# Self-attention projection, score and value scheduling around the first heads, and a split completion signal for the final residual add

A Trainium2 kernel in raw Bass, reviewed for correctness before it was run.

## The reference

~~~python
import numpy as np
import jax
import jax.numpy as jnp
def _softmax(x, axis=-1):
    return jax.nn.softmax(x, axis=axis)
def _gelu(x):
    return jax.nn.gelu(x, approximate=True)
def _silu(x):
    return jax.nn.silu(x)
def _sigmoid(x):
    return jax.nn.sigmoid(x)
def _layernorm(x, axis=-1, eps=1e-05):
    m = jnp.mean(x, axis=axis, keepdims=True)
    v = jnp.var(x, axis=axis, keepdims=True)
    return (x - m) / jnp.sqrt(v + eps)
def _scatter_add(tgt, idx, src, axis=0):
    return tgt.at[idx].add(src)
def _segment_sum(src, seg, n):
    return jax.ops.segment_sum(src, seg, n)
kernel_name = 'mk_perceiver_d1_seqx_r2_feef65'
def setup_inputs(seed: int=0):
    np.random.seed(seed)
    _w = jnp.asarray
    def _rec_inputs():
        import jax
        import jax.numpy as jnp
        _rk = jax.random.key(seed)
        x = -0.0003929 + 0.9999 * jax.random.normal(jax.random.fold_in(_rk, 1), (1, 256, 512), jnp.float32)
        _lenS = 256 - jax.random.randint(jax.random.fold_in(_rk, 7), (1,), 0, max(1, 256 // 4) + 1, jnp.int32)
        _lenS2 = 25088 - jax.random.randint(jax.random.fold_in(_rk, 8), (1,), 0, max(1, 25088 // 4) + 1, jnp.int32)
        _ctx_1024P = jax.random.normal(jax.random.fold_in(_rk, 11), (1, 16, 512), jnp.float32)
        _ctx_1024c = jax.random.dirichlet(jax.random.fold_in(_rk, 511), 0.3 * jnp.ones((16,), jnp.float32), (1, 25088))
        _ctx_1024t = jnp.einsum('bsk,bkd->bsd', _ctx_1024c, _ctx_1024P)
        _ctx_1024t = _ctx_1024t * jax.lax.rsqrt(jnp.mean(jnp.square(_ctx_1024t)) + 1e-12) * 0.953939
        ctx_1024 = 4.13588e-05 + 0.999923 * (_ctx_1024t + 0.3 * jax.random.normal(jax.random.fold_in(_rk, 611), (1, 25088, 512), jnp.float32))
        return (x, ctx_1024)
    x, ctx_1024 = _rec_inputs()
    def _L0_xattn_setup():
        import jax, jax.numpy as jnp
        import numpy as np
        H = 512
        B = 8
        L_CHAR = 1024
        L_SUB = 512
        def _linear(x, W, b):
            return jnp.einsum('blh,oh->blo', x, W) + b
        def _interp_linear(x, out_len):
            L_in = x.shape[1]
            pos = (jnp.arange(out_len, dtype=x.dtype) + 0.5) * (L_in / out_len) - 0.5
            pos = jnp.clip(pos, 0.0, L_in - 1)
            lo = jnp.floor(pos).astype(jnp.int32)
            hi = jnp.minimum(lo + 1, L_in - 1)
            w = (pos - lo.astype(x.dtype))[None, :, None]
            return x[:, lo] * (1 - w) + x[:, hi] * w
        key = jax.random.key(seed)
        ks = jax.random.split(key, 18)
        s = 0.02
        inp = {'char_emb': jax.random.normal(ks[0], (B, L_CHAR, H), jnp.float32), 'subword_emb': jax.random.normal(ks[1], (B, L_SUB, H), jnp.float32)}
        names = ['Wq_c', 'Wk_s', 'Wv_s', 'Wq_s', 'Wk_c', 'Wv_c']
        for i, n in enumerate(names):
            inp[n] = jax.random.normal(ks[2 + 2 * i], (H, H), jnp.float32) * s
            inp['b' + n[1:]] = jax.random.normal(ks[3 + 2 * i], (H,), jnp.float32) * s
        inp['Wg'] = jax.random.normal(ks[14], (H, 2 * H), jnp.float32) * s
        inp['bg'] = jax.random.normal(ks[15], (H,), jnp.float32) * s
        return inp
    _L0_xattn_all = _L0_xattn_setup()
    _L0_xattn_in = {k: v for k, v in _L0_xattn_all.items() if k in ('Wq_c', 'bq_c', 'Wk_s', 'bk_s', 'Wv_s', 'bv_s', 'Wq_s', 'bq_s', 'Wk_c', 'bk_c', 'Wv_c', 'bv_c', 'Wg', 'bg')}
    del _L0_xattn_all
    def _L0_attn_setup():
        import jax, jax.numpy as jnp
        import numpy as np
        D_MODEL, D_K, D_V, N_HEADS = (512, 64, 64, 16)
        BATCH, N_CTX = (2, 1024)
        def half_causal_allowed(n):
            i = jnp.arange(n)[:, None]
            j = jnp.arange(n)[None, :]
            top = (i < n // 2) & (j < n // 2)
            bot = (i >= n // 2) & (j <= i)
            return top | bot
        key = jax.random.key(seed)
        ks = jax.random.split(key, 8)
        s_in = 1.0 / np.sqrt(D_MODEL)
        s_out = 1.0 / np.sqrt(D_V * N_HEADS)
        return {'x': jax.random.normal(ks[0], (BATCH, N_CTX, D_MODEL), jnp.float32), 'Wq': jax.random.uniform(ks[1], (D_MODEL, D_K * N_HEADS), jnp.float32, -s_in, s_in), 'bq': jax.random.uniform(ks[2], (D_K * N_HEADS,), jnp.float32, -s_in, s_in), 'Wk': jax.random.uniform(ks[3], (D_MODEL, D_K * N_HEADS), jnp.float32, -s_in, s_in), 'bk': jax.random.uniform(ks[4], (D_K * N_HEADS,), jnp.float32, -s_in, s_in), 'Wv': jax.random.uniform(ks[5], (D_MODEL, D_V * N_HEADS), jnp.float32, -s_in, s_in), 'bv': jax.random.uniform(ks[6], (D_V * N_HEADS,), jnp.float32, -s_in, s_in), 'Wo': jax.random.uniform(ks[7], (D_V * N_HEADS, D_MODEL), jnp.float32, -s_out, s_out)}
    _L0_attn_all = _L0_attn_setup()
    _L0_attn_in = {k: v for k, v in _L0_attn_all.items() if k in ('Wq', 'bq', 'Wk', 'bk', 'Wv', 'bv', 'Wo')}
    del _L0_attn_all
    def _L0_ffn_setup():
        import jax, jax.numpy as jnp
        import numpy as np
        H = 512
        I = 1024
        E = 32
        B, S = (4, 1024)
        def _grouped_mm(a, w, group_sizes):
            return jax.lax.ragged_dot(a, w, group_sizes)
        def _swiglu(x, gw, uw, dw):
            return jax.nn.silu(x @ gw) * (x @ uw) @ dw
        key = jax.random.key(seed)
        ks = jax.random.split(key, 8)
        scale = 0.02
        inp = {'hidden_states': jax.random.normal(ks[0], (B, S, H), dtype=jnp.float32), 'gate_w': jax.random.normal(ks[1], (H, E), dtype=jnp.float32) * scale, 'shared_gate_w': jax.random.normal(ks[2], (H, I), dtype=jnp.float32) * scale, 'shared_up_w': jax.random.normal(ks[3], (H, I), dtype=jnp.float32) * scale, 'shared_down_w': jax.random.normal(ks[4], (I, H), dtype=jnp.float32) * scale, 'routed_gate_w': jax.random.normal(ks[5], (E, H, I), dtype=jnp.float32) * scale, 'routed_up_w': jax.random.normal(ks[6], (E, H, I), dtype=jnp.float32) * scale, 'routed_down_w': jax.random.normal(ks[7], (E, I, H), dtype=jnp.float32) * scale}
        return inp
    _L0_ffn_all = _L0_ffn_setup()
    _L0_ffn_in = {k: v for k, v in _L0_ffn_all.items() if k in ('gate_w', 'shared_gate_w', 'shared_up_w', 'shared_down_w', 'routed_gate_w', 'routed_up_w', 'routed_down_w')}
    del _L0_ffn_all
    return {'x': x, 'ctx_1024': ctx_1024, 'L0_xattn_Wq_c': _L0_xattn_in['Wq_c'], 'L0_xattn_bq_c': _L0_xattn_in['bq_c'], 'L0_xattn_Wk_s': _L0_xattn_in['Wk_s'], 'L0_xattn_bk_s': _L0_xattn_in['bk_s'], 'L0_xattn_Wv_s': _L0_xattn_in['Wv_s'], 'L0_xattn_bv_s': _L0_xattn_in['bv_s'], 'L0_xattn_Wq_s': _L0_xattn_in['Wq_s'], 'L0_xattn_bq_s': _L0_xattn_in['bq_s'], 'L0_xattn_Wk_c': _L0_xattn_in['Wk_c'], 'L0_xattn_bk_c': _L0_xattn_in['bk_c'], 'L0_xattn_Wv_c': _L0_xattn_in['Wv_c'], 'L0_xattn_bv_c': _L0_xattn_in['bv_c'], 'L0_xattn_Wg': _L0_xattn_in['Wg'], 'L0_xattn_bg': _L0_xattn_in['bg'], 'L0_attn_Wq': _L0_attn_in['Wq'], 'L0_attn_bq': _L0_attn_in['bq'], 'L0_attn_Wk': _L0_attn_in['Wk'], 'L0_attn_bk': _L0_attn_in['bk'], 'L0_attn_Wv': _L0_attn_in['Wv'], 'L0_attn_bv': _L0_attn_in['bv'], 'L0_attn_Wo': _L0_attn_in['Wo'], 'L0_ffn_gate_w': _L0_ffn_in['gate_w'], 'L0_ffn_shared_gate_w': _L0_ffn_in['shared_gate_w'], 'L0_ffn_shared_up_w': _L0_ffn_in['shared_up_w'], 'L0_ffn_shared_down_w': _L0_ffn_in['shared_down_w'], 'L0_ffn_routed_gate_w': _L0_ffn_in['routed_gate_w'], 'L0_ffn_routed_up_w': _L0_ffn_in['routed_up_w'], 'L0_ffn_routed_down_w': _L0_ffn_in['routed_down_w']}
def reference(x, ctx_1024, L0_xattn_Wq_c, L0_xattn_bq_c, L0_xattn_Wk_s, L0_xattn_bk_s, L0_xattn_Wv_s, L0_xattn_bv_s, L0_xattn_Wq_s, L0_xattn_bq_s, L0_xattn_Wk_c, L0_xattn_bk_c, L0_xattn_Wv_c, L0_xattn_bv_c, L0_xattn_Wg, L0_xattn_bg, L0_attn_Wq, L0_attn_bq, L0_attn_Wk, L0_attn_bk, L0_attn_Wv, L0_attn_bv, L0_attn_Wo, L0_ffn_gate_w, L0_ffn_shared_gate_w, L0_ffn_shared_up_w, L0_ffn_shared_down_w, L0_ffn_routed_gate_w, L0_ffn_routed_up_w, L0_ffn_routed_down_w):
    import jax
    import jax.numpy as jnp
    def _L0_xattn_ref(char_emb, subword_emb, Wq_c, bq_c, Wk_s, bk_s, Wv_s, bv_s, Wq_s, bq_s, Wk_c, bk_c, Wv_c, bv_c, Wg, bg):
        import jax, jax.numpy as jnp
        import numpy as np
        H = 512
        B = 8
        L_CHAR = 1024
        L_SUB = 512
        def _linear(x, W, b):
            return jnp.einsum('blh,oh->blo', x, W) + b
        def _interp_linear(x, out_len):
            L_in = x.shape[1]
            pos = (jnp.arange(out_len, dtype=x.dtype) + 0.5) * (L_in / out_len) - 0.5
            pos = jnp.clip(pos, 0.0, L_in - 1)
            lo = jnp.floor(pos).astype(jnp.int32)
            hi = jnp.minimum(lo + 1, L_in - 1)
            w = (pos - lo.astype(x.dtype))[None, :, None]
            return x[:, lo] * (1 - w) + x[:, hi] * w
        h = char_emb.shape[-1]
        scale = 1.0 / jnp.sqrt(jnp.asarray(h, char_emb.dtype))
        Q_char = _linear(char_emb, Wq_c, bq_c)
        K_sub = _linear(subword_emb, Wk_s, bk_s)
        V_sub = _linear(subword_emb, Wv_s, bv_s)
        scores = jnp.einsum('bqh,bkh->bqk', Q_char, K_sub) * scale
        char2sub = jnp.einsum('bqk,bkh->bqh', jax.nn.softmax(scores, axis=-1), V_sub)
        Q_sub = _linear(subword_emb, Wq_s, bq_s)
        K_char = _linear(char_emb, Wk_c, bk_c)
        V_char = _linear(char_emb, Wv_c, bv_c)
        scores2 = jnp.einsum('bqh,bkh->bqk', Q_sub, K_char) * scale
        sub2char = jnp.einsum('bqk,bkh->bqh', jax.nn.softmax(scores2, axis=-1), V_char)
        L_char = char_emb.shape[1]
        if sub2char.shape[1] != L_char:
            sub2char = _interp_linear(sub2char, L_char)
        gate_in = jnp.concatenate([char2sub, sub2char], axis=-1)
        gate = jax.nn.sigmoid(jnp.einsum('blh,oh->blo', gate_in, Wg) + bg)
        return gate * char2sub + (1 - gate) * sub2char
    def _L0_attn_ref(x, Wq, bq, Wk, bk, Wv, bv, Wo):
        import jax, jax.numpy as jnp
        import numpy as np
        D_MODEL, D_K, D_V, N_HEADS = (512, 64, 64, 16)
        BATCH, N_CTX = (2, 1024)
        def half_causal_allowed(n):
            i = jnp.arange(n)[:, None]
            j = jnp.arange(n)[None, :]
            top = (i < n // 2) & (j < n // 2)
            bot = (i >= n // 2) & (j <= i)
            return top | bot
        b, n, _ = x.shape
        h, dk, dv = (N_HEADS, D_K, D_V)
        q = (x @ Wq + bq).reshape(b, n, h, dk).transpose(0, 2, 1, 3)
        k = (x @ Wk + bk).reshape(b, n, h, dk).transpose(0, 2, 1, 3)
        v = (x @ Wv + bv).reshape(b, n, h, dv).transpose(0, 2, 1, 3)
        scores = jnp.einsum('bhqd,bhkd->bhqk', q / jnp.sqrt(jnp.float32(dk)), k)
        allowed = half_causal_allowed(n)
        scores = jnp.where(allowed, scores, -jnp.inf)
        attn = jax.nn.softmax(scores, axis=-1)
        out = jnp.einsum('bhqk,bhkd->bhqd', attn, v)
        out = out.transpose(0, 2, 1, 3).reshape(b, n, h * dv)
        return out @ Wo
    def _L0_ffn_ref(hidden_states, gate_w, shared_gate_w, shared_up_w, shared_down_w, routed_gate_w, routed_up_w, routed_down_w):
        import jax, jax.numpy as jnp
        import numpy as np
        H = 512
        I = 1024
        E = 32
        B, S = (4, 1024)
        def _grouped_mm(a, w, group_sizes):
            return jax.lax.ragged_dot(a, w, group_sizes)
        def _swiglu(x, gw, uw, dw):
            return jax.nn.silu(x @ gw) * (x @ uw) @ dw
        b, s, h = hidden_states.shape
        x = hidden_states.reshape(-1, h)
        shared_out = _swiglu(x, shared_gate_w, shared_up_w, shared_down_w)
        logits = x @ gate_w
        topk_ids = jnp.argmax(logits, axis=-1)
        topk_val = jnp.max(logits, axis=-1)
        scores = jax.nn.sigmoid(topk_val)[:, None]
        xs = x * scores
        tokens_per_expert = jnp.zeros((E,), jnp.int32).at[topk_ids].add(1)
        order = jnp.argsort(topk_ids)
        sorted_x = xs[order]
        g = _grouped_mm(sorted_x, routed_gate_w, tokens_per_expert)
        u = _grouped_mm(sorted_x, routed_up_w, tokens_per_expert)
        d = _grouped_mm(jax.nn.silu(g) * u, routed_down_w, tokens_per_expert)
        inv = jnp.argsort(order)
        routed_out = d[inv]
        return (shared_out + routed_out).reshape(b, s, h)
    x = x + _L0_xattn_ref(_layernorm(x, axis=-1), ctx_1024, L0_xattn_Wq_c, L0_xattn_bq_c, L0_xattn_Wk_s, L0_xattn_bk_s, L0_xattn_Wv_s, L0_xattn_bv_s, L0_xattn_Wq_s, L0_xattn_bq_s, L0_xattn_Wk_c, L0_xattn_bk_c, L0_xattn_Wv_c, L0_xattn_bv_c, L0_xattn_Wg, L0_xattn_bg)
    x = x + _L0_attn_ref(_layernorm(x, axis=-1), L0_attn_Wq, L0_attn_bq, L0_attn_Wk, L0_attn_bk, L0_attn_Wv, L0_attn_bv, L0_attn_Wo)
    x = x + _L0_ffn_ref(_layernorm(x, axis=-1), L0_ffn_gate_w, L0_ffn_shared_gate_w, L0_ffn_shared_up_w, L0_ffn_shared_down_w, L0_ffn_routed_gate_w, L0_ffn_routed_up_w, L0_ffn_routed_down_w)
    return x
_drawn_inputs = setup_inputs
def setup_inputs(seed=0):
    import zlib
    import numpy as np
    out = dict(_drawn_inputs(seed))
    spreads = {}
    factors = {'L0_xattn_Wq_c': 6.737,
     'L0_xattn_bq_c': 8.0,
     'L0_xattn_Wk_s': 6.923,
     'L0_xattn_bk_s': 8.0,
     'L0_xattn_bv_s': 4.925,
     'L0_xattn_Wq_s': 8.0,
     'L0_xattn_bq_s': 8.0,
     'L0_xattn_Wk_c': 8.0,
     'L0_xattn_bk_c': 8.0,
     'L0_xattn_Wv_c': 4.007,
     'L0_xattn_bv_c': 5.114,
     'L0_xattn_Wg': 8.0,
     'L0_xattn_bg': 8.0,
     'L0_attn_Wq': 5.31,
     'L0_attn_bq': 8.0,
     'L0_attn_Wk': 5.319,
     'L0_attn_bk': 8.0,
     'L0_attn_bv': 3.492}
    for name, (base, spread) in spreads.items():
        noise = np.random.default_rng([zlib.crc32(name.encode()), seed]).standard_normal(out[name].shape)
        drawn = base * np.exp(spread * noise) if base else spread * noise
        out[name] = jnp.asarray(drawn.astype(out[name].dtype))
    for name, factor in factors.items():
        out[name] = (out[name] * factor).astype(out[name].dtype)
    return out
~~~

## The kernel before

This version passed the check below.

Parts that the change does not touch are left out, as marked.

~~~python
import concourse.bass as bass
from concourse import mybir
from contextlib import ExitStack
F32 = mybir.dt.float32
F32R = mybir.dt.float32r
BF16 = mybir.dt.bfloat16
I32 = mybir.dt.int32
ACT = mybir.ActivationFunctionType
ALU = mybir.AluOpType
AX_X = mybir.AxisListType.X
P = 128
D = 512
NQ = 256
NK = 25088
HC = D // P
QT = NQ // P
BLK = 512
NB = NK // BLK
KT = BLK // P
NSEL = 2 * NQ
NH = 16
DK = 64
DA = NH * DK
AC = DA // P
HB = 3
E = 32
FI = 1024
IC = FI // P
GE = 8
SLOT = 32
OV = NQ // SLOT - 1
RING = 3
JG = P // SLOT
GW = FI // JG
XSCALE = float(D) ** -0.5
ASCALE = float(DK) ** -0.5
EPS = 1e-5
LOWEST = -3.0e38
MASKED = -1.0e30
assert NB * BLK == NK and NB % 2 == 1 and (E - 2) % RING == 0 and NSEL == HC * P
class Chain:
    def __init__(self, eng, sem):
        self.eng, self.sem, self.n, self.i, self.per = eng, sem, 0, None, 0
    def __call__(self, ins):
        self.n += 1
        ins.then_inc(self.sem, 1)
        self.eng.wait_ge(self.sem, self.n if self.i is None else self.i * self.per + self.n)
    def enter(self, i, per):
        self.i, self.per, self.mark = i, per, self.n
# ... lines 50 to 52 left out
def perceiver_layer(nc, a):
    with ExitStack() as ctx:
        LOW = 16512
        RINGB = 81888
        WB = D * FI * 4 // P
# ... lines 58 to 60 left out
        def place(name, shape, dt=F32):
            size = 4 if dt in (F32, F32R, I32) else 2
            for s in shape[1:]:
                size *= s
# ... lines 65 to 99 left out
        an = place("an", [P, QT, D])
        a_t = place("a_t", [P, HC, NQ])
        qpad = place("qpad", [P, AC, 2, NQ])
        k_t = place("k_t", [P, AC, NQ])
# ... lines 104 to 168 left out
        w_k = at("w_k", [P, HC, DA], F32, RINGB + (2 * 3 + 1) * WB)
        w_v = at("w_v", [P, HC, DA], F32, RINGB + (2 * 3 + 2) * WB)
        w_o = at("w_o", [P, AC, D], F32, RINGB + 2 * 3 * WB)
        o_t = at("o_t", [P, AC, NQ], F32, RINGB + (2 * 3 + 1) * WB)
        patt = at("patt", [P, HB, 384], F32, RINGB + (2 * 3 + 1) * WB + 8192)
        patt_t = at("patt_t", [P, 2, 384], F32, small)
        wg = [at(f"wg{k}", [P, HC, FI], F32, RINGB + 3 * k * WB) for k in range(RING)]
        wu = [at(f"wu{k}", [P, HC, FI], F32, RINGB + (3 * k + 1) * WB) for k in range(RING)]
        wd = [at(f"wd{k}", [P, IC, D], F32, RINGB + (3 * k + 2) * WB) for k in range(RING)]
        ps = ctx.enter_context(nc.psum_tensor("ps", [P, 8, 512], F32))
        def bank(k, n=1):
            return ps[:, k, :] if n == 1 else ps[:, k:k + n, :]
        b_qc, b_kc, b_ks, b_qs = cols[:, 0:4], cols[:, 4:8], cols[:, 8:12], cols[:, 12:16]
        b_q, b_k = cols[:, 16:24], cols[:, 24:32]
        r_vc, r_vs, r_g, r_v = rows[:, 0:D], rows[:, D:2 * D], rows[:, 2 * D:3 * D], rows[:, 3 * D:5 * D]
        names = """
        x_loaded0 x_loaded1 cols_loaded rows_loaded wqc_loaded wks_loaded wkc_loaded wqs_loaded wvc_loaded sel_loaded
        wg2_loaded wg1_loaded wvs_loaded nat_loaded0 nat_loaded1 ctt_loaded0 ctt_loaded1 watt_loaded wo_loaded
        gw_loaded0 gw_loaded1 gw_loaded2 uw_loaded0 uw_loaded1 uw_loaded2 dw_loaded0 dw_loaded1 dw_loaded2
        wr_loaded out_stored
        identb_made ident_made consts_made pool_step dve_step act_step
        var_ready sd_ready
        xn_ready ct_in_psum ct_ready0 ct_ready1 qc_in_psum qc_ready kc_in_psum kc_ready qk_in_psum cb_in_psum
        qhi_ready qlo_ready rep_ready bias2_in_psum bias2_ready kq_in_psum kq_ready vc_in_psum vc_ready
        sc2_in_psum sc2_taken neg2_ready p2_ready pavg_ready pavgt_in_psum pavgt_ready s2ct_in_psum s2ct_ready
        s2c_in_psum s2c_ready gate2_in_psum gate2_ready
        nat_hi_ready nat_lo_ready ctt_hi_ready ctt_lo_ready scores_ready bias_ready exp_ready alpha_ready
        pt_in_psum pt_hi_ready pt_lo_ready pv_in_psum acc_ready
        acct_in_psum acct_ready c2s_in_psum c2s_ready c2st_in_psum c2st_ready gate1_in_psum z_ready
        gate_ready an_ready at_in_psum at_ready0 at_ready1 qpad_zero qa_in_psum qa_evac_act qa_evac_dve ka_in_psum ka_ready
        va_in_psum va_ready
        as_in_psum abias_ready aexp_ready aprob_ready apt_in_psum apt_ready aot_in_psum aot_ready ao_in_psum
        y_ready yt_in_psum yt_ready logits_in_psum maxlog_ready token_scale_ready onehot_ready ranks_in_psum
        sh_gate_in_psum sh_up_in_psum sh_silu_ready sh_h_ready sh_down_done
        gsel_ready gather_in_psum gather_ready slotrep_ready slotrow_in_psum slotrow_ready
        xg_ready gate_done silu_ready up_done h_ready ht_in_psum ht_ready down_done d_ready scat_ready
        scatter_done overflow_known out_ready
        """.split()
        s = {n: ctx.enter_context(nc.semaphore(n)) for n in names}
        x_loaded = [s["x_loaded0"], s["x_loaded1"]]
        nat_loaded = [s["nat_loaded0"], s["nat_loaded1"]]
        ctt_loaded = [s["ctt_loaded0"], s["ctt_loaded1"]]
        gw_loaded = [s["gw_loaded0"], s["gw_loaded1"], s["gw_loaded2"]]
        uw_loaded = [s["uw_loaded0"], s["uw_loaded1"], s["uw_loaded2"]]
        dw_loaded = [s["dw_loaded0"], s["dw_loaded1"], s["dw_loaded2"]]
        def cell(k, n=1):
            return st[:, k:k + n]
        stats, mv, rstd = cell(0, 12), cell(12, 4), cell(16, 2)
        cb, mrun, nbias, dmax = cell(18, 2), [cell(20, 2), cell(22, 2)], [cell(24, 2), cell(26, 2)], cell(28, 2)
        bmax, alpha, rsum, lrun = cell(30, 2), [cell(32, 2), cell(34, 2)], [cell(36, 2), cell(38, 2)], cell(40, 2)
        lrec, max2, neg2, sum2, rec2 = cell(42, 2), cell(44, 4), cell(48, 4), cell(52, 4), cell(80, 4)
        amax, aneg, asum, arec = ([cell(k + 2 * m, 2) for m in range(HB)] for k in (60, 68, 84, 92))
        var, sd, newt = cell(76, 2), cell(78, 2), cell(58, 2)
        block = ctx.enter_context(nc.Block())
        head_bank = [6, 7, 2]
        def shared_bank(i):
            return i if i < 2 else 6 + i % 2
        places = [1, 2, 0]
        def chunks(w, n=P):
            return w.rearrange("(c p) n -> p c n", p=n)
        @block.sync
        def _(sp):
            for t in range(QT):
                sp.dma_start(x[:, t, :], a["x"].rearrange("a (t p) d -> p (a t) d", p=P)[:, t, :]).then_inc(x_loaded[t], 16)
            for dst, src, sem in ((w_qc, a["w_qc_t"], s["wqc_loaded"]), (w_kc, a["w_kc_t"], s["wkc_loaded"]),
                                  (w_ks, a["w_ks"], s["wks_loaded"]), (w_qs, a["w_qs"], s["wqs_loaded"])):
                sp.dma_start(dst[:, :, :], chunks(src)).then_inc(sem, 16)
                if dst is w_qc:
                    sp.dma_start(cols[:, :], a["bias_cols"]).then_inc(s["cols_loaded"], 16)
            sp.dma_start(rows[:, :], a["bias_rows"].partition_broadcast(P)).then_inc(s["rows_loaded"], 16)
            def load_block(b, par):
                first = b * BLK
                sp.dma_start(ctt[par][:, :, :], chunks(a["ctx_t"])[:, :, bass.ds(first, BLK)]).then_inc(ctt_loaded[par], 16)
# ... lines 242 to 257 left out
            sp.dma_start(w_gate1[:, :, :], chunks(a["w_g_t"][0:D, :])).then_inc(s["wg1_loaded"], 16)
            for b, dst, src in ((3, w_k, "w_k"), (4, w_v, "w_v"), (5, w_q, "w_q")):
                next_block(b, b % 2)
                sp.dma_start(dst[:, :, :], chunks(a[src])).then_inc(s["watt_loaded"], 16)
# ... lines 262 to 282 left out
            g2, u2, d2 = expert_weights(2)
            sp.wait_ge(s["va_in_psum"], 4)
            sp.dma_start(wd[2][:, :, :], d1).then_inc(dw_loaded[2], 16)
            sp.wait_ge(s["ao_in_psum"], 2)
# ... lines 287 to 325 left out
            with sp.Fori(2, (E - 2) // RING) as g:
                for k in range(RING):
                    next_expert(g * RING + 2 + k, places[k], done=g * RING + k)
            sp.wait_ge(s["overflow_known"], 1)
            more = sp.value_load(eo_i[0:1, 7:8], min_val=0, max_val=OV)
            with sp.If(more > 0):
# ... lines 332 to 338 left out
            for t in range(QT):
                sp.wait_ge(s["out_ready"], t + 1)
                sp.dma_start(a["out"].rearrange("a (t p) d -> p (a t) d", p=P)[:, t, :], x[:, t, :]).then_inc(s["out_stored"], 16)
            sp.wait_ge(s["out_stored"], 32)
# ... lines 343 to 368 left out
        def _(pe):
# ... lines 370 to 383 left out
            def project_tile(t, out, w, act, outs, sem=None, every=1):
                for o in outs:
                    for c in range(HC):
                        last = mm(out[:, o, t * P:(t + 1) * P], w[:, c, o * P:(o + 1) * P], act[:, c, t * P:(t + 1) * P],
                                  start=(c == 0), stop=(c == HC - 1))
                    if sem is not None and o % every == every - 1:
                        last.then_inc(sem, 1)
            def by_chunk(k, n=HC):
# ... lines 392 to 498 left out
            with pe.Fori(0, (NB - 1) // 2) as i:
                for par in (1, 0):
                    b = i * 2 + (1 if par else 2)
                    scores(b, par)
                    products(b - 1, 1 - par)
# ... lines 504 to 509 left out
            keep_warm(20, 2)
            pe.wait_ge(s["acct_ready"], 2)
            pe.wait_ge(s["wvs_loaded"], 16)
            for t in range(QT):
                for c in range(HC):
                    last = mm(ps[:, 2 + t, :], acc_t[:, c, t * P:(t + 1) * P], w_vs[:, c, :], start=(c == 0), stop=(c == HC - 1))
                last.then_inc(s["c2s_in_psum"], 1)
            for t in range(QT):
                pe.wait_ge(s["c2s_ready"], t + 1)
                for c in range(HC):
                    last = pe.transpose(ps[:, 4 + t, c * P:(c + 1) * P], c2s[:, t, c * P:(c + 1) * P], ident[:, :])
                last.then_inc(s["c2st_in_psum"], 1)
            pe.wait_ge(s["wg1_loaded"], 16)
            for t in range(QT):
                pe.wait_ge(s["c2st_ready"], t + 1)
                for c in range(HC):
                    last = mm(ps[:, 6 + t, :], c2s_t[:, c, t * P:(t + 1) * P], w_gate1[:, c, :], start=(c == 0), stop=(c == HC - 1))
                last.then_inc(s["gate1_in_psum"], 1)
            keep_warm(108, 0)
            transpose_tile(0, an, s["an_ready"], s["at_in_psum"])
            keep_warm(12, 2)
            pe.wait_ge(s["at_ready0"], 1)
            pe.wait_ge(s["watt_loaded"], 48)
            project_tile(0, by_chunk(2, AC), w_q, a_t, range(AC // 2))
            transpose_tile(1, an, s["an_ready"], s["at_in_psum"])
            project_tile(0, by_chunk(2, AC), w_q, a_t, range(AC // 2, AC))
            pe.wait_ge(s["at_ready1"], 1)
            project_tile(1, by_chunk(2, AC), w_q, a_t, range(AC), s["qa_in_psum"])
            k_bank = [6, 6, 7, 7, 0, 0, 1, 1]
            for o in range(AC):
                for c in range(HC):
                    last = mm(ps[:, k_bank[o], (o % 2) * NQ:(o % 2 + 1) * NQ], w_k[:, c, o * P:(o + 1) * P], a_t[:, c, :],
                              start=(c == 0), stop=(c == HC - 1))
                last.then_inc(s["ka_in_psum"], 1)
            pe.wait_ge(s["qa_evac_act"], AC)
            pe.wait_ge(s["qa_evac_dve"], AC)
            for t in range(QT):
                for n in range(2):
                    for c in range(HC):
                        last = mm(ps[:, 2 + 2 * t + n, :], a_t[:, c, t * P:(t + 1) * P], w_v[:, c, n * D:(n + 1) * D],
                                  start=(c == 0), stop=(c == HC - 1))
                    last.then_inc(s["va_in_psum"], 1)
            def head_scores(h):
                c, half, o = h // 2, h % 2, ps[:, head_bank[h % HB], :]
                if h >= HB:
                    pe.wait_ge(s["aexp_ready"], h - HB + 1)
                mm(o[:, 0:P], qpad[:, c, half, 0:P], k_t[:, c, 0:P], start=True, stop=True)
                mm(o[:, P:2 * P], qpad[:, c, half, P:2 * P], k_t[:, c, 0:P], start=True, stop=True)
                mm(o[:, 2 * P:3 * P], qpad[:, c, half, P:2 * P], k_t[:, c, P:2 * P], start=True, stop=False)
                mm(o[:, 2 * P:3 * P], identb[:, :], maskb[:, :], start=False, stop=True).then_inc(s["as_in_psum"], 1)
            def head_transposes(h):
                pe.wait_ge(s["aprob_ready"], h + 1)
                for k in range(3):
                    last = pe.transpose(ps[:, h % 2, k * P:(k + 1) * P], patt[:, h % HB, k * P:(k + 1) * P], ident[:, :])
                last.then_inc(s["apt_in_psum"], 1)
            def head_products(h):
                c, half = h // 2, h % 2
                pe.wait_ge(s["apt_ready"], h + 1)
                if half == 0 and c:
                    pe.wait_ge(s["aot_ready"], c)
                o = ps[DK * half:DK * (half + 1), 4, :]
                va0, va1 = (va[:, t, h * DK:(h + 1) * DK] for t in range(QT))
                mm(o[:, 0:P], va0, patt_t[:, h % 2, 0:P], start=True, stop=True)
                mm(o[:, P:NQ], va0, patt_t[:, h % 2, P:2 * P], start=True, stop=False)
                last = mm(o[:, P:NQ], va1, patt_t[:, h % 2, 2 * P:3 * P], start=False, stop=True)
                if half:
                    last.then_inc(s["aot_in_psum"], 1)
            def output_part(c, t):
                pe.wait_ge(s["aot_ready"], c + 1)
                last = mm(ps[:, 3 + 2 * t, :], o_t[:, c, t * P:(t + 1) * P], w_o[:, c, :], start=(c == 0), stop=(c == AC - 1))
                if c == AC - 1:
                    last.then_inc(s["ao_in_psum"], 1)
            pe.wait_ge(s["ka_ready"], AC)
            pe.wait_ge(s["va_ready"], 1)
            for h in range(HB - 1):
                head_scores(h)
            pe.wait_ge(s["va_ready"], 4)
            pe.wait_ge(s["wo_loaded"], 16)
            for h in range(NH):
                if h + HB - 1 < NH:
                    head_scores(h + HB - 1)
                head_transposes(h)
                if h:
                    head_products(h - 1)
                if h >= 3:
                    output_part((h - 3) // 2, (h - 3) % 2)
            output_part(AC - 2, 1)
            head_products(NH - 1)
            keep_warm(8, 6)
            for t in range(QT):
                output_part(AC - 1, t)
            keep_warm(70, 6)
            for t in range(QT):
                transpose_tile(t, y, s["y_ready"], s["yt_in_psum"])
            keep_warm(19, 7)
            pe.wait_ge(s["yt_ready"], 2)
            pe.wait_ge(s["wr_loaded"], 16)
            for t in range(QT):
                for c in range(HC):
                    last = mm(ps[:, 6, t * E:(t + 1) * E], y_t[:, c, t * P:(t + 1) * P], w_router[:, c, :],
                              start=(c == 0), stop=(c == HC - 1))
                    keep_warm(1, 7)
            last.then_inc(s["logits_in_psum"], 1)
            pe.wait_ge(gw_loaded[0], 16)
            def shared_chunk(i):
                gate, o = i < IC, i % IC
                if i == 3:
                    pe.wait_ge(s["slotrow_ready"], 1)
                if i >= 4 and i - 2 < IC:
                    pe.wait_ge(s["sh_silu_ready"], i - 1)
                if i - 2 >= IC:
                    pe.wait_ge(s["sh_h_ready"], i - 1 - IC)
                if i == IC:
                    pe.wait_ge(uw_loaded[0], 16)
                for c in range(HC):
                    last = mm(ps[:, shared_bank(i), 0:NQ], (wg if gate else wu)[0][:, c, o * P:(o + 1) * P], y_t[:, c, :],
                              start=(c == 0), stop=(c == HC - 1))
                last.then_inc(s["sh_gate_in_psum"] if gate else s["sh_up_in_psum"], 1)
            shared_chunk(0)
            pe.wait_ge(s["onehot_ready"], 1)
# ... lines 630 to 635 left out
            def tokens_to_slots(part):
                src_all = gsel_ov if part == E // GE else gsel[:, :, part * GE:(part + 1) * GE, :]
                pe.wait_ge(s["gsel_ready"], part + 1)
                for c in range(HC):
# ... lines 640 to 647 left out
            def expert(n, k, rnd, first=False, last_one=False, gate_w=None, shared=()):
                gate_w = wg[k] if gate_w is None else gate_w
                pe.wait_ge(s["xg_ready"], n + 1)
                pe.wait_ge(gw_loaded[k], rnd)
# ... lines 652 to 657 left out
                for c in range(HC):
                    for j in range(JG):
                        last = mm(ps[j * SLOT:(j + 1) * SLOT, 1, 0:GW], xg[:, c, :], wu[k][:, c, j * GW:(j + 1) * GW],
                                  start=(c == 0), stop=(c == HC - 1))
                last.then_inc(s["up_done"], 1)
                if first:
                    pe.wait_ge(s["slotrep_ready"], 1)
                    for t in range(QT):
                        last = pe.transpose(ps[:, 7, t * P:(t + 1) * P], slot_rep[:, t, :], ident[:, :])
                    last.then_inc(s["slotrow_in_psum"], 1)
                if shared:
                    shared_chunk(shared[0])
                pe.wait_ge(s["h_ready"], n + 1)
                for m in range(2):
                    last = pe.transpose(ps[:, 2, m * P:(m + 1) * P], hh[:, m * P:(m + 1) * P], ident[:, :])
                last.then_inc(s["ht_in_psum"], 1)
                if shared:
                    shared_chunk(shared[1])
                if last_one:
                    keep_warm(48, 6)
                pe.wait_ge(s["ht_ready"], n + 1)
                pe.wait_ge(dw_loaded[k], rnd)
                for m in range(2):
                    for j in range(JG):
                        last = mm(ps[j * SLOT:(j + 1) * SLOT, 3, :], hh_t[:, m, j * SLOT:(j + 1) * SLOT],
                                  wd[k][:, 2 * j + m, :], start=(m == 0), stop=(m == 1))
                last.then_inc(s["down_done"], 1)
                if shared:
                    shared_chunk(shared[2])
                if last_one:
                    keep_warm(20, 6)
                pe.wait_ge(s["d_ready"], n + 1)
                pe.wait_ge(s["scat_ready"], n + 1)
                for t in range(QT):
                    last = mm(ps[:, 4 + t, :], scat[:, t * P:(t + 1) * P], dd[:, :], start=first, stop=True,
                              skip_group_check=True)
                last.then_inc(s["scatter_done"], 1)
            expert(0, 1, 16, first=True, shared=(2, 3, 4))
            expert(1, 2, 16, shared=(5, 6, 7))
            expert(2, 1, 32, gate_w=wg_early, shared=(8, 9, 10))
            expert(3, 2, 32, shared=(11, 12, 13))
            shared_chunk(14)
            shared_chunk(15)
            pe.wait_ge(s["sh_h_ready"], IC)
            pe.wait_ge(dw_loaded[0], 16)
            for i in range(IC):
                for t in range(QT):
                    last = mm(ps[:, 4 + t, :], h_t[:, i, t * P:(t + 1) * P], wd[0][:, i, :], start=False, stop=True,
                              skip_group_check=True)
            last.then_inc(s["sh_down_done"], 1)
            for part in range(1, E // GE):
                tokens_to_slots(part)
            expert(4, 0, 32)
            with pe.Fori(1, (E - 2) // RING - 1) as g:
                for k in range(RING):
                    expert(g * RING + 2 + k, places[k], g * 16 + 32)
            for k in range(RING):
                expert(E - RING + k, places[k], 16 * ((E - 2) // RING + 1), last_one=(k == RING - 1))
            pe.wait_ge(s["overflow_known"], 1)
            more = pe.value_load(eo_i[0:1, 7:8], min_val=0, max_val=OV)
            with pe.If(more > 0):
                tokens_to_slots(E // GE)
                with pe.Fori(0, OV) as o:
                    expert(o + E, 0, o * 16 + 16 * ((E - 2) // RING + 2))
        @block.scalar
        def _(act):
            step = Chain(act, s["act_step"])
            def deviation(k, t0=0, t1=QT):
                act.wait_ge(s["var_ready"], k + 1)
                act.activation(sd[:, t0:t1], var[:, t0:t1], ACT.Sqrt).then_inc(s["sd_ready"], 1)
            def columns_hi(b, par, sixteens):
                act.wait_ge(ctt_loaded[par], sixteens)
                act.activation(ctt_hi[par][:, :, :], ctt[par][:, :, :], ACT.Copy).then_inc(s["ctt_hi_ready"], 1)
# ... lines 731 to 744 left out
            def two_blocks(i, last=False):
                for par in (1, 0):
                    b = i * 2 + (1 if par else 2)
                    probs_hi(b - 1)
                    rows_hi(b, par, i * 16 + (16 if par else 32))
                    if par or not last:
                        columns_hi(b + 1, 1 - par, i * 16 + 32)
# ... lines 752 to 794 left out
            act.wait_ge(s["at_in_psum"], 1)
            act.activation(a_t[:, :, 0:P], ps[:, 0, :].rearrange("p (c n) -> p c n", n=P), ACT.Copy).then_inc(s["at_ready0"], 1)
            act.wait_ge(s["qpad_zero"], 1)
            for o in range(AC):
# ... lines 799 to 806 left out
            for h in range(NH):
                act.wait_ge(s["abias_ready"], h + 1)
                o, m = ps[:, head_bank[h % HB], :], h % HB
                act.activation(patt[:, m, 0:P], o[:, 0:P], ACT.Exp, bias=aneg[m][:, 0:1], scale=ASCALE,
                               accum_out=asum[m][:, 0:1])
                act.activation(patt[:, m, P:3 * P], o[:, P:3 * P], ACT.Exp, bias=aneg[m][:, 1:2], scale=ASCALE,
                               accum_out=asum[m][:, 1:2]).then_inc(s["aexp_ready"], 1)
                if h >= 1:
                    act.wait_ge(s["apt_in_psum"], h)
                    act.activation(patt_t[:, (h - 1) % 2, :], ps[:, (h - 1) % 2, 0:3 * P], ACT.Copy).then_inc(s["apt_ready"], 1)
                if h >= 3 and h % 2:
                    pair_out((h - 3) // 2)
            act.wait_ge(s["apt_in_psum"], NH)
# ... lines 820 to 829 left out
            def slots_out(part):
                n = OV if part == E // GE else GE
                for c in range(HC):
                    act.wait_ge(s["gather_in_psum"], part * HC + c + 1)
# ... lines 834 to 863 left out
            for n in range(E - RING, E):
                expert(n, more=(n < E - 1))
            act.wait_ge(s["overflow_known"], 1)
            more = act.value_load(eo_i[0:1, 7:8], min_val=0, max_val=OV)
            with act.If(more > 0):
# ... lines 869 to 874 left out
        def _(dve):
# ... lines 876 to 979 left out
            def two_blocks(i, last=False):
                for par in (1, 0):
                    b = i * 2 + (1 if par else 2)
                    probs_lo(b - 1)
                    rows_lo(b, par)
                    dve.wait_ge(s["alpha_ready"], b)
                    block_max(b, par)
                    if par or not last:
                        columns_lo(b + 1, 1 - par)
                    accumulate(b - 1, 1 - par)
            with dve.Fori(0, (NB - 1) // 2 - 1) as i:
                step.enter(i, 8)
                two_blocks(i)
            step.leave((NB - 1) // 2 - 1)
            two_blocks((NB - 1) // 2 - 1, last=True)
            probs_lo(NB - 1)
            accumulate(NB - 1, 0)
            step(dve.reciprocal(lrec, lrun))
            dve.wait_ge(s["acct_in_psum"], 1)
            dve.tensor_copy(acc_t[:, 2:4, :], ps[:, 1, :].rearrange("p (c n) -> p c n", n=NQ)).then_inc(s["acct_ready"], 1)
            for t in range(QT):
                dve.wait_ge(s["c2s_in_psum"], t + 1)
                dve.scalar_tensor_tensor(c2s[:, t, :], ps[:, 2 + t, :], lrec[:, t:t + 1], r_vs, ALU.mult, ALU.add
                                         ).then_inc(s["c2s_ready"], 1)
            dve.wait_ge(s["c2st_in_psum"], QT)
            step(dve.tensor_tensor(x[:, :, :], x[:, :, :], s2c[:, :, :], ALU.add))
            step(dve.tensor_tensor(c2s[:, :, :], c2s[:, :, :], s2c[:, :, :], ALU.subtract))
            for t in range(QT):
                dve.wait_ge(s["gate1_in_psum"], t + 1)
                dve.tensor_tensor(gate[:, t, :], ps[:, 6 + t, :], gate2[:, t, :], ALU.add).then_inc(s["z_ready"], 1)
                dve.wait_ge(s["gate_ready"], t + 1)
                step(dve.tensor_tensor(c2s[:, t, :], c2s[:, t, :], gate[:, t, :], ALU.mult))
                step(dve.tensor_tensor(x[:, t, :], x[:, t, :], c2s[:, t, :], ALU.add))
                row_stats(t)
            layernorm(2, an, s["an_ready"])
            dve.wait_ge(s["at_in_psum"], 2)
            dve.tensor_copy(a_t[:, :, P:2 * P], ps[:, 1, :].rearrange("p (c n) -> p c n", n=P)).then_inc(s["at_ready1"], 1)
            k_bank = [6, 6, 7, 7, 0, 0, 1, 1]
            for o in range(AC):
                dve.wait_ge(s["ka_in_psum"], o // 2 * 2 + 2)
                dve.tensor_scalar(k_t[:, o, :], ps[:, k_bank[o], (o % 2) * NQ:(o % 2 + 1) * NQ], b_k[:, o:o + 1], None,
                                  ALU.add).then_inc(s["ka_ready"], 1)
            for n in range(4):
                dve.wait_ge(s["va_in_psum"], n + 1)
                dve.tensor_tensor(va[:, n // 2, (n % 2) * D:(n % 2 + 1) * D], ps[:, 2 + n, :], r_v[:, (n % 2) * D:(n % 2 + 1) * D],
                                  ALU.add).then_inc(s["va_ready"], 1)
            def head_max(h):
                m, o = h % HB, ps[:, head_bank[h % HB], :]
                dve.wait_ge(s["as_in_psum"], h + 1)
                dve.reduce_max(amax[m][:, 0:1], o[:, 0:P], AX_X)
                step(dve.reduce_max(amax[m][:, 1:2], o[:, P:3 * P], AX_X))
                dve.tensor_scalar(aneg[m], amax[m], -ASCALE, None, ALU.mult).then_inc(s["abias_ready"], 1)
            def head_norm(h):
                m = h % HB
                dve.wait_ge(s["aexp_ready"], h + 1)
                step(dve.reciprocal(arec[m], asum[m]))
                dve.tensor_scalar(patt[:, m, 0:P], patt[:, m, 0:P], arec[m][:, 0:1], None, ALU.mult)
                dve.tensor_scalar(patt[:, m, P:3 * P], patt[:, m, P:3 * P], arec[m][:, 1:2], None, ALU.mult
                                  ).then_inc(s["aprob_ready"], 1)
            for h in range(HB - 1):
                head_max(h)
            for h in range(NH):
                head_norm(h)
                if h + HB - 1 < NH:
                    head_max(h + HB - 1)
            for t in range(QT):
                dve.wait_ge(s["ao_in_psum"], t + 1)
                step(dve.tensor_tensor(x[:, t, :], x[:, t, :], ps[:, 3 + 2 * t, :], ALU.add))
                row_stats(t)
            layernorm(3, y, s["y_ready"])
            dve.wait_ge(s["yt_in_psum"], 2)
            dve.tensor_copy(y_t[:, :, P:2 * P], ps[:, 1, :].rearrange("p (c n) -> p c n", n=P)).then_inc(s["yt_ready"], 1)
            dve.wait_ge(s["logits_in_psum"], 1)
            step(dve.tensor_copy(logits[:, :, :], ps[:, 6, 0:QT * E].rearrange("p (t e) -> p t e", e=E)))
            dve.reduce_max(maxlog, logits[:, :, :], AX_X).then_inc(s["maxlog_ready"], 1)
            dve.wait_ge(s["maxlog_ready"], 1)
            wide = [P, QT, E]
            step(dve.tensor_tensor(onehot[:, :, :], logits[:, :, :], maxlog.unsqueeze(2).to_broadcast(wide), ALU.is_equal))
            step(dve.tensor_scalar(iota_m[:, :], iota32[:, :], float(-E), None, ALU.add))
            step(dve.tensor_tensor(logits[:, :, :], onehot[:, :, :], iota_m[:, :].unsqueeze(1).to_broadcast(wide), ALU.mult))
            step(dve.tensor_reduce(eidm, logits[:, :, :], axis=AX_X, op=ALU.min))
            dve.tensor_tensor(onehot[:, :, :], iota_m[:, :].unsqueeze(1).to_broadcast(wide),
                              eidm.unsqueeze(2).to_broadcast(wide), ALU.is_equal).then_inc(s["onehot_ready"], 1)
            dve.wait_ge(s["token_scale_ready"], 1)
            dve.wait_ge(s["onehot_ready"], 1)
            for t in range(QT):
                step(dve.tensor_scalar(y[:, t, :], y[:, t, :], tscale[:, t:t + 1], None, ALU.mult))
            dve.wait_ge(s["ranks_in_psum"], 1)
            step(dve.tensor_tensor(logits[:, :, :], ps[:, 6, 64:128].rearrange("p (t e) -> p t e", e=E), onehot[:, :, :], ALU.mult))
            step(dve.tensor_reduce(rank, logits[:, :, :], axis=AX_X, op=ALU.add))
            step(dve.tensor_tensor(rank_hot[:, :, :], iota32[:, :].unsqueeze(1).to_broadcast(wide),
                                   rank.unsqueeze(2).to_broadcast(wide), ALU.is_equal))
            def selection(part):
                for t in range(QT):
                    last = dve.tensor_tensor(gsel[:, t, part * GE:(part + 1) * GE, :],
                                             onehot[:, t, part * GE:(part + 1) * GE].unsqueeze(2).to_broadcast([P, GE, SLOT]),
                                             rank_hot[:, t, :].unsqueeze(1).to_broadcast([P, GE, SLOT]), ALU.mult)
# ... lines 1077 to 1125 left out
                dve.wait_ge(s["down_done"], n + 1)
                dve.tensor_copy(dd[:, :], ps[:, 3, :]).then_inc(s["d_ready"], 1)
                for i in shared[2:]:
                    shared_h(i)
            expert(0, first=True)
            expert(1)
            for part in range(1, E // GE):
                selection(part)
            expert(2, shared=(0, 1, 2))
            expert(3, shared=(3, 4, 5))
            shared_h(6)
            shared_h(7)
            cmp_oe = cmp[:, :, :].rearrange("p e r -> p (e r)").rearrange("p (r e) -> p r e", e=E)
            oe = [P, OV, E]
            step(dve.tensor_tensor(cmp_oe, upto.unsqueeze(1).to_broadcast(oe), iota32[:, 0:OV].unsqueeze(2).to_broadcast(oe), ALU.is_le))
            step(dve.tensor_reduce(eo[:, 0:OV], cmp_oe, axis=AX_X, op=ALU.add))
            step(dve.tensor_scalar(eo[:, 0:OV], eo[:, 0:OV], float(E - 1), None, ALU.min))
            step(dve.tensor_copy(eo[:, OV:OV + 1], upto[:, E - 1:E]))
            dve.tensor_copy(eo_i[:, :], eo).then_inc(s["overflow_known"], 1)
            step(dve.tensor_tensor(tsel, iota32[:, 0:OV].unsqueeze(1).to_broadcast(tw), tile_no.unsqueeze(2).to_broadcast(tw), ALU.is_equal))
            step(dve.tensor_tensor(tsel, tsel, is_more.unsqueeze(2).to_broadcast(tw), ALU.mult))
            step(dve.tensor_tensor(rank_hot[:, :, :], iota32[:, :].unsqueeze(1).to_broadcast(wide),
                                   rem.unsqueeze(2).to_broadcast(wide), ALU.is_equal))
            for t in range(QT):
                last = dve.tensor_tensor(gsel_ov[:, t, :, :], tsel[:, t, :].unsqueeze(2).to_broadcast([P, OV, SLOT]),
                                         rank_hot[:, t, :].unsqueeze(1).to_broadcast([P, OV, SLOT]), ALU.mult)
            last.then_inc(s["gsel_ready"], 1)
            expert(4)
            with dve.Fori(1, (E - 2) // RING) as g:
                for k in range(RING):
                    expert(g * RING + 2 + k)
            more = dve.value_load(eo_i[0:1, 7:8], min_val=0, max_val=OV)
            with dve.If(more > 0):
                with dve.Fori(0, OV) as o:
                    expert(o + E)
                dve.wait_ge(s["scatter_done"], E + OV)
            dve.wait_ge(s["scatter_done"], E)
            for t in range(QT):
                dve.tensor_tensor(x[:, t, :], x[:, t, :], ps[:, 4 + t, :], ALU.add).then_inc(s["out_ready"], 1)
def kernel(**inputs):
    import numpy as np
    import concourse.bacc as bacc
    from concourse.bass_utils import run_bass_kernel_spmd
    g = {k: np.asarray(v) for k, v in inputs.items()}
    ctx = g["ctx_1024"].reshape(NK, D)
    def cut(b):
        return b.reshape(-1, P).T
    gap = NK // NQ
    near = np.concatenate([ctx[gap // 2 - 1::gap], ctx[gap // 2::gap]])
    arrays = dict(
        x=g["x"], ctx_rows=ctx, ctx_t=ctx.T, sel_t=near.T,
        w_qc_t=g["L0_xattn_Wq_c"].T, w_kc_t=g["L0_xattn_Wk_c"].T, w_vc_t=g["L0_xattn_Wv_c"].T,
        w_vs_t=g["L0_xattn_Wv_s"].T, w_g_t=g["L0_xattn_Wg"].T, w_ks=g["L0_xattn_Wk_s"], w_qs=g["L0_xattn_Wq_s"],
        bias_cols=np.concatenate([cut(g[n]) for n in ("L0_xattn_bq_c", "L0_xattn_bk_c", "L0_xattn_bk_s", "L0_xattn_bq_s",
                                                      "L0_attn_bq", "L0_attn_bk")], axis=1),
        bias_rows=np.concatenate([g[n] for n in ("L0_xattn_bv_c", "L0_xattn_bv_s", "L0_xattn_bg", "L0_attn_bv")]),
        w_q=g["L0_attn_Wq"], w_k=g["L0_attn_Wk"], w_v=g["L0_attn_Wv"], w_o=g["L0_attn_Wo"],
        w_router=g["L0_ffn_gate_w"], s_gate=g["L0_ffn_shared_gate_w"], s_up=g["L0_ffn_shared_up_w"],
        s_down=g["L0_ffn_shared_down_w"], r_gate=g["L0_ffn_routed_gate_w"], r_up=g["L0_ffn_routed_up_w"],
        r_down=g["L0_ffn_routed_down_w"])
    arrays = {k: np.ascontiguousarray(v) for k, v in arrays.items()}
    nc = bacc.Bacc("TRN2", target_bir_lowering=False, num_devices=1)
    aps = {k: nc.dram_tensor(f"in_{k}", v.shape, mybir.dt.from_np(v.dtype), kind="ExternalInput").ap()
           for k, v in arrays.items()}
    aps["out"] = nc.dram_tensor("out", (1, NQ, D), F32, kind="ExternalOutput").ap()
    perceiver_layer(nc, aps)
    result = run_bass_kernel_spmd(nc, [{f"in_{k}": v for k, v in arrays.items()}], core_ids=[0])
    return result.results[0]["out"]
~~~

## The change

The change overlaps the start of the self-attention heads with the value projection. TensorE projects one value quarter, issues the first head scores as soon as the keys are evacuated, and then projects the other three quarters, while VectorE takes the first two row maxima before it evacuates those quarters. At the end of the layer, a new semaphore `sums0_done` marks the last expert's scatter into bank 4. The first half of the residual add and its store can then start while the second half is still accumulating.

~~~diff
--- before.py
+++ after.py
@@ -201,9 +201,9 @@
         y_ready yt_in_psum yt_ready logits_in_psum maxlog_ready token_scale_ready onehot_ready ranks_in_psum
         sh_gate_in_psum sh_up_in_psum sh_silu_ready sh_h_ready sh_down_done
         gsel_ready gather_in_psum gather_ready slotrep_ready slotrow_in_psum slotrow_ready
         xg_ready gate_done silu_ready up_done h_ready ht_in_psum ht_ready down_done d_ready scat_ready
-        scatter_done overflow_known out_ready
+        scatter_done sums0_done overflow_known out_ready
         """.split()
         s = {n: ctx.enter_context(nc.semaphore(n)) for n in names}
         x_loaded = [s["x_loaded0"], s["x_loaded1"]]
         nat_loaded = [s["nat_loaded0"], s["nat_loaded1"]]
@@ -542,14 +542,14 @@
                               start=(c == 0), stop=(c == HC - 1))
                 last.then_inc(s["ka_in_psum"], 1)
             pe.wait_ge(s["qa_evac_act"], AC)
             pe.wait_ge(s["qa_evac_dve"], AC)
-            for t in range(QT):
-                for n in range(2):
-                    for c in range(HC):
-                        last = mm(ps[:, 2 + 2 * t + n, :], a_t[:, c, t * P:(t + 1) * P], w_v[:, c, n * D:(n + 1) * D],
-                                  start=(c == 0), stop=(c == HC - 1))
-                    last.then_inc(s["va_in_psum"], 1)
+            def values(n):
+                t, h = n // 2, n % 2
+                for c in range(HC):
+                    last = mm(ps[:, 2 + n, :], a_t[:, c, t * P:(t + 1) * P], w_v[:, c, h * D:(h + 1) * D],
+                              start=(c == 0), stop=(c == HC - 1))
+                last.then_inc(s["va_in_psum"], 1)
             def head_scores(h):
                 c, half, o = h // 2, h % 2, ps[:, head_bank[h % HB], :]
                 if h >= HB:
                     pe.wait_ge(s["aexp_ready"], h - HB + 1)
@@ -578,12 +578,16 @@
                 pe.wait_ge(s["aot_ready"], c + 1)
                 last = mm(ps[:, 3 + 2 * t, :], o_t[:, c, t * P:(t + 1) * P], w_o[:, c, :], start=(c == 0), stop=(c == AC - 1))
                 if c == AC - 1:
                     last.then_inc(s["ao_in_psum"], 1)
+            values(0)
             pe.wait_ge(s["ka_ready"], AC)
+            head_scores(0)
+            head_scores(1)
+            for n in range(1, 4):
+                values(n)
             pe.wait_ge(s["va_ready"], 1)
-            for h in range(HB - 1):
-                head_scores(h)
+            head_scores(2)
             pe.wait_ge(s["va_ready"], 4)
             pe.wait_ge(s["wo_loaded"], 16)
             for h in range(NH):
                 if h + HB - 1 < NH:
@@ -690,8 +694,10 @@
                 pe.wait_ge(s["scat_ready"], n + 1)
                 for t in range(QT):
                     last = mm(ps[:, 4 + t, :], scat[:, t * P:(t + 1) * P], dd[:, :], start=first, stop=True,
                               skip_group_check=True)
+                    if last_one and t == 0:
+                        last.then_inc(s["sums0_done"], 1)
                 last.then_inc(s["scatter_done"], 1)
             expert(0, 1, 16, first=True, shared=(2, 3, 4))
             expert(1, 2, 16, shared=(5, 6, 7))
             expert(2, 1, 32, gate_w=wg_early, shared=(8, 9, 10))
@@ -1018,9 +1024,9 @@
             for o in range(AC):
                 dve.wait_ge(s["ka_in_psum"], o // 2 * 2 + 2)
                 dve.tensor_scalar(k_t[:, o, :], ps[:, k_bank[o], (o % 2) * NQ:(o % 2 + 1) * NQ], b_k[:, o:o + 1], None,
                                   ALU.add).then_inc(s["ka_ready"], 1)
-            for n in range(4):
+            def values_out(n):
                 dve.wait_ge(s["va_in_psum"], n + 1)
                 dve.tensor_tensor(va[:, n // 2, (n % 2) * D:(n % 2 + 1) * D], ps[:, 2 + n, :], r_v[:, (n % 2) * D:(n % 2 + 1) * D],
                                   ALU.add).then_inc(s["va_ready"], 1)
             def head_max(h):
@@ -1035,10 +1041,13 @@
                 step(dve.reciprocal(arec[m], asum[m]))
                 dve.tensor_scalar(patt[:, m, 0:P], patt[:, m, 0:P], arec[m][:, 0:1], None, ALU.mult)
                 dve.tensor_scalar(patt[:, m, P:3 * P], patt[:, m, P:3 * P], arec[m][:, 1:2], None, ALU.mult
                                   ).then_inc(s["aprob_ready"], 1)
-            for h in range(HB - 1):
-                head_max(h)
+            values_out(0)
+            head_max(0)
+            head_max(1)
+            for n in range(1, 4):
+                values_out(n)
             for h in range(NH):
                 head_norm(h)
                 if h + HB - 1 < NH:
                     head_max(h + HB - 1)
@@ -1158,10 +1167,10 @@
             with dve.If(more > 0):
                 with dve.Fori(0, OV) as o:
                     expert(o + E)
                 dve.wait_ge(s["scatter_done"], E + OV)
-            dve.wait_ge(s["scatter_done"], E)
-            for t in range(QT):
+            for t in range(QT):
+                dve.wait_ge(s["scatter_done"] if t else s["sums0_done"], E if t else 1)
                 dve.tensor_tensor(x[:, t, :], x[:, t, :], ps[:, 4 + t, :], ALU.add).then_inc(s["out_ready"], 1)
 def kernel(**inputs):
     import numpy as np
     import concourse.bacc as bacc
~~~

## The check

The check is the build for the chip, then a run in the instruction-level simulator with its race detector on. The run must end, and the outputs must be finite and agree with the reference within bounds. The ways it can end:

A. it passes
B. a data race: two accesses to the same memory (SBUF, PSUM or DRAM) that nothing orders, a PSUM bank conflict among them
C. a semaphore race: a wait that different increments can meet, or an increment or clear that is not ordered with a wait and can change what the wait sees
D. deadlock or hang: instructions wait on each other for ever, whether the build finds the cycle, the simulator stops, or the run times out
E. NaN or inf turns up in an output or on the way
F. wrong values: finite, but they differ from the reference by more than the check allows
G. a read of memory that was never written or still holds another tile's data, or an access out of bounds
H. the build refuses the kernel: no space, an operand or instruction that the hardware rules do not allow, or a check of the builder such as low-precision accumulation
I. the chip stops the program with an error

## The review, before the run

**Head scores, counted call by call (least trust).** `HB = 3`, so the old prologue `for h in range(HB - 1)` issued heads 0 and 1. The loop's `head_scores(h + HB - 1)` then issued heads 2 to 15, which made 16 calls. The new prologue issues heads 0 and 1 and adds `head_scores(2)` after `va_ready` 1. The loop is untouched and at h = 0 it issues `head_scores(2)` again. That makes 17 calls and 17 increments of `as_in_psum`.

- Bank 2 is `head_bank[2]`. The first call raises `as_in_psum` to 3. VectorE's `head_max(2)` waits `as_in_psum` >= 3 and then reads `ps[:, 2, 0:384]`.
- The second call rewrites the same columns with `start=True`. Its guard `if h >= HB` does not apply at h = 2. The only waits before it are `va_ready` 4 and `wo_loaded` 16, and neither depends on `head_max(2)`. Nothing orders this write with VectorE's read of bank 2.
- The overlap in time is plausible. After `va_ready` reaches 4, TensorE starts the rewrite. VectorE needs only a reciprocal and two `tensor_scalar` instructions of `head_norm(0)` before `head_max(2)`, because `as_in_psum` may already be 3. The Trainium skill's PSUM page says a TensorE write beside another engine's access to one bank and quadrant is an error and is not arbitrated.
- Every later count is off by one. `head_max(3)` waits for 4, which the duplicate supplies, while `head_scores(3)` raises the count to 5. VectorE may therefore read bank 6 before or during head 3's write. The same holds through head 15, which waits for 16 while its own increment is the 17th.

Rewriting bank 2 gives the same final bytes, but the mask is added last, so a reader can see unmasked scores. Wrong values are possible, but the unordered accesses come first.

**Semaphore race.** Only TensorE increments `as_in_psum`, in order, so the increment that meets each wait is determined. It is the wrong increment, but not an ambiguous one.

**Value projection.** `2 + n` equals the old `2 + 2 * t + n`, and the weight slices match. Banks 2 to 5 are free after `qa_evac_act` and `qa_evac_dve`. The first `head_scores(2)` follows `va_ready` 1, so bank 2 has been evacuated by then. Banks 3 to 5 are reused only after `va_ready` 4. Safe.

**Early heads 0 and 1.** Banks 6 and 7 held key outputs, and `ka_ready` AC covers them. `patt` lies over the upper part of `w_k`. Its first write follows `abias_ready`, which follows `as_in_psum` 1, and that comes after all key matmuls on TensorE. Safe.

**Weight reuse.** `w_v` shares its place with `wd[2]`. The load still waits `va_in_psum` 4, which is now raised by `values(3)`. Safe.

**Deadlock.** TensorE's `values(0)` needs nothing new. VectorE finishes the keys, then `values_out(0)`, then two maxima. TensorE issues both score sets before it waits on any `va_ready`. There is no cycle, and extra increments cannot starve a `wait_ge`.

**Step chain.** `head_max` and `values_out` move within VectorE's own program order, so the `dve_step` counts follow emission order. Safe.

**Final add.** `last_one` is true for one expert, so `sums0_done` is incremented once, on the last bank 4 matmul of round E - 1. VectorE reads bank 4 after that, while TensorE may write only bank 5. Bank 5 still waits `scatter_done` E. With overflow, VectorE first waits `E + OV`, so both banks are final. Safe.

**Build.** There is one more semaphore, about 146 names against the 256 on the core, of which some are reserved. Shapes and dtypes are unchanged.

Chances: A 2%, B 92%, C 2%, D 1%, E 0.5%, F 1.5%, G 0.3%, H 0.4%, I 0.3%.

Forecast: B.

## The result

The version failed with a data race.

~~~text
PsumBankConflict: PSUM bank conflict (core 0): DVE READ(ps) and the earlier PE WRITE(ps) both use PSUM bank 2, partitions 0-31, and nothing orders them: the earlier instruction is PE instruction #3381 and engine DVE is only synchronized with PE instructions through #3377. Two engines may not access one 2048-byte PSUM bank within the same 32-partition quadrant at the same time, reads included and whether or not their bytes overlap (here partitions 0-127 on PE and 0-127 on DVE): the bank is one single-ported RAM per partition and the hardware does not arbitrate. On trn2 the NEFF runs to completion and NRT reports TRAINIUM_NC_ERROR_TYPE_PSUM_COLLISION (NRT_EXEC_COMPLETED_WITH_ERR, code 1004), a colliding read can return corrupted data and a colliding Activation or DVE write is mostly dropped; measured for every pairing of a PE write, an Activation read or write and a DVE read or write in one block, clean across quadrants and across banks. Order the two with a semaphore wait, or put them on different banks. (neuron-cc's scheduler fences such pairs, in a pass concourse does not run; Tile serializes the accesses to each PSUM bank.)
Prior Instruction I-1337 :  PE Matmult out=[dt.float32@ps_set+1280:[[4096, 128], [1, 128]]] in=[dt.bfloat16@maskb_51_set:[[128, 128], [1, 128]], dt.bfloat16@identb_50_set:[[128, 128], [1, 128]]] start_tensor_calc=False stop_tensor_calc=True tile_size=(128, 128) tile_position=(0, 0)  update:S[as_in_psum]++1
Current Instruction I-3366 : DVE TensorReduce wait:S[as_in_psum]>=3 out=[dt.float32@st_60_set+64:[[100, 128], [1, 1]]] in=[dt.float32@ps_set+1024:[[4096, 128], [1, 128]]] op=AluOpType.max axis=AxisListType.X 
~~~

## The repair

A later version passed the same check. Against the failing version:

~~~diff
--- before.py
+++ after.py
@@ -579,20 +579,18 @@
                 last = mm(ps[:, 3 + 2 * t, :], o_t[:, c, t * P:(t + 1) * P], w_o[:, c, :], start=(c == 0), stop=(c == AC - 1))
                 if c == AC - 1:
                     last.then_inc(s["ao_in_psum"], 1)
             values(0)
             pe.wait_ge(s["ka_ready"], AC)
             head_scores(0)
             head_scores(1)
             for n in range(1, 4):
                 values(n)
-            pe.wait_ge(s["va_ready"], 1)
-            head_scores(2)
             pe.wait_ge(s["va_ready"], 4)
             pe.wait_ge(s["wo_loaded"], 16)
             for h in range(NH):
                 if h + HB - 1 < NH:
                     head_scores(h + HB - 1)
                 head_transposes(h)
                 if h:
                     head_products(h - 1)
                 if h >= 3:
~~~

## Why

`head_scores(2)` is emitted twice. The new prologue ends with `pe.wait_ge(s["va_ready"], 1)` and `head_scores(2)`. The loop still issues `head_scores(h + HB - 1)`, which with `HB = 3` is `head_scores(2)` again at h = 0. The old prologue, `for h in range(HB - 1)`, stopped at head 1. The version therefore makes 17 calls for 16 heads, and `as_in_psum` rises 17 times.

The message fits this count. The VectorE instruction is a max reduce with `wait:S[as_in_psum]>=3`, reading 128 columns at `ps_set+1024`. Bank 2 starts at element 2 × 512 = 1024, so this is the first reduce of `head_max(2)`, over `o[:, 0:P]`.

The TensorE instruction is the `identb`/`maskb` matmul at `ps_set+1280`. That is 1024 + 256, the columns `o[:, 2 * P:3 * P]` of the same bank. Heads 0 and 1 give increments 1 and 2, and the first call for head 2 gives increment 3, which satisfies VectorE's wait.

The tool puts that synchronization point at PE instruction #3377 and the conflicting write at #3381. Four instructions later fits one more `head_scores` of four matmuls, the last one carrying increment 4. The bytes of the two accesses do not overlap, but they share a bank and partitions, and that is enough for the conflict.

In code order on TensorE, only the waits for `va_ready` 4 and `wo_loaded` 16 stand between the two calls. The first does not depend on `head_max(2)`, because VectorE raises `va_ready` to 4 before it reaches `head_norm(0)` and then `head_max(2)`. The second cannot depend on it either: in the version before, which passed, the scores of head 2 were issued after that wait. The guard inside `head_scores`, `if h >= HB`, does not apply to h = 2. In the other direction, `as_in_psum` >= 3 covers only the first call. The second call and the read are unordered both ways.

The extra increment also shifts every later wait by one. `head_max(3)` waits for 4, which the duplicate supplies, while the matmuls of head 3 raise the count to 5. From head 3 on, a reader can start before its own scores are in the bank. The run stopped at the first conflict, so these later effects are not run.

The repair deletes the two lines. Head 2 is then issued once, in the loop, for 2 + 14 = 16 calls, and increment h + 1 again belongs to head h. This is a cure: it removes the extra write and the shifted count, and hides nothing.

Deleting `head_scores(2)` does the work. The wait for `va_ready` 1 only protected the early call's use of bank 2. The remaining wait for `va_ready` 4 covers it, since VectorE raises `va_ready` in order.

The repair leaves the rest of the change in place, and that version passed. Issuing `values(0)` before heads 0 and 1, moving the other three quarters and the two maxima, and adding `sums0_done` are therefore not the cause.

Keeping the early call and skipping head 2 in the loop would restore the count too; that is not run. The evidence does not settle whether the failing version would have produced wrong numbers had the conflict not stopped it.

## On a chip

Yes, it can do harm: the Trainium skill's PSUM page reports that a TensorE write overlapping a VectorE read in one bank and quadrant ends with status 1004, and that colliding readers mostly get wrong data. By the code, the shifted `as_in_psum` count would also let later heads read scores before they are written. Whether the accesses overlap in time on a chip was not run.

## The review in hindsight

The review named the cause and chose the right letter. The deciding step was to count calls over prologue and loop: "The loop is untouched and at h = 0 it issues `head_scores(2)` again." It then matched increment 3 to VectorE's wait and checked that the guard `if h >= HB` does not apply at h = 2. The tool's message shows those two accesses: the `as_in_psum` >= 3 read of bank 2 and the repeated mask matmul.

It also closed the moved value projections, the early heads 0 and 1 and `sums0_done` as safe, and the repaired version keeps all of these and passes. Its remark that the counter fault is a wrong but unambiguous increment kept it from choosing the semaphore race. No real flaw shows.

## What to carry to other kernels

When a software-pipelined prologue is lengthened, recount the calls over prologue and loop, and check that the loop no longer issues a call that the prologue has taken over, while the loop's other work still runs for every index. A repeated producer call rewrites a bank that a reader may hold, and it also shifts a counting semaphore, so later waits are met by the wrong increment. Rewriting a bank with identical data, or touching other columns of it, does not make the access safe: the conflict goes by bank and quadrant. Also check that the producer's reuse guard covers the added call; here `if h >= HB` did not.
